# A change to a kernel

A Trainium2 kernel in raw Bass. Each change is traced through the code before it is run; then its result is given, and at the end why.

## The inputs

From the reference program:

~~~python
kernel_name = 'mk_hybrid_d1_jaxref_r8_2bd4e3'
~~~

The reference program's inputs, by name, type and shape:

~~~text
L0_attn_a_x: float32 [4, 512, 256]
L0_attn_a_w_qkv: float32 [256, 768]
L0_attn_a_b_qkv: float32 [768]
L0_attn_a_pool_q: float32 [4, 256]
L0_attn_a_w_lm_qkv: float32 [256, 768]
L0_attn_a_b_lm_qkv: float32 [768]
L0_attn_a_w_lm_out: float32 [256, 256]
L0_attn_a_b_lm_out: float32 [256]
L0_attn_a_w_l2t_q: float32 [256, 256]
L0_attn_a_b_l2t_q: float32 [256]
L0_attn_a_w_l2t_out: float32 [256, 256]
L0_attn_a_b_l2t_out: float32 [256]
L0_attn_a_w_lm_kv: float32 [256, 512]
L0_attn_a_b_lm_kv: float32 [512]
L0_attn_a_w_out: float32 [256, 256]
L0_attn_a_b_out: float32 [256]
L0_attn_a_w_gate: float32 [256, 32]
L0_attn_a_b_gate: float32 [32]
L0_attn_b_weight_qkv: float32 [384, 256]
L0_attn_b_weight_proj: float32 [256, 256]
L0_ffn_wg: float32 [8, 256]
L0_ffn_sh_gate: float32 [512, 256]
L0_ffn_sh_up: float32 [512, 256]
L0_ffn_sh_down: float32 [256, 512]
L0_ffn_ex_gate: float32 [8, 512, 256]
L0_ffn_ex_up: float32 [8, 512, 256]
L0_ffn_ex_down: float32 [8, 256, 512]
~~~

## The kernel

This version passes the check below. Parts that the changes do not touch are left out, as marked.

~~~python
from contextlib import ExitStack
import numpy as np
import concourse.bass as bass
from concourse import mybir
F32 = mybir.dt.float32
BF16 = mybir.dt.bfloat16
I32 = mybir.dt.int32
U32 = mybir.dt.uint32
ALU = mybir.AluOpType
ACT = mybir.ActivationFunctionType
AX = mybir.AxisListType
P = 128
B, L, D = 4, 512, 256
T = L // P
NT = B * T
KC = D // P
LN_EPS = 1e-5
# ... lines 18 to 30 left out
SEQ, BATCH = B, L
# ... lines 32 to 35 left out
E, TOPK, FF = 8, 2, 512
NW = E + 1
# ... lines 38 to 44 stand in the diff
    f = np.float32
    inv = (f(1.0) / f(10000.0) ** (np.arange(0, DH, 2, dtype=f) / f(DH))).astype(f)
# ... lines 47 to 87 left out
    tab["tilestart"] = np.broadcast_to(np.arange(ROUTED) * float(P), (P, ROUTED))
# ... lines 89 to 105 left out
def build(nc, x_d, const_d, table_d, wa_d, pq_d, ba_d, ra_d, wb_d, pb_d, wg_d, we_d, out_d):
    with ExitStack() as ctx:
        x = ctx.enter_context(nc.sbuf_tensor("x", [P, NT, D], F32))
# ... lines 109 to 119 stand in the diff
def table(stage, name, rows=slice(0, P)):
    off, n = TABLE_AT[name]
    return stage[rows, off:off + n]
def attention_a(nc, x, cst, mean, rstd, bank, x_d, const_d, table_d, wa_d, pq_d, ba_d, ra_d, slots_x):
    with ExitStack() as ctx:
        def sb(name, shape, dt=F32):
            return ctx.enter_context(nc.sbuf_tensor(name, shape, dt))
        def sem(name):
            return ctx.enter_context(nc.semaphore(name))
# ... lines 129 to 141 left out
        st6 = sb("st6", [P, NT, 6])
        mv = sb("mv", [P, NT, 2])
        newton = sb("newton", [P, 2, NT])
        xn = sb("xn", [P, T, D])
# ... lines 146 to 188 left out
        stage = kd[:, :, :, :, :].rearrange("p a b c d -> p (a b c d)").bitcast(F32)
# ... lines 190 to 210 left out
        ident = const(cst, "ident")
# ... lines 212 to 222 left out
        def _(sp):
            xv = x_d.rearrange("b (t p) d -> b p t d", p=P)
            for b in range(B):
                sp.dma_start(x[:, b * T:(b + 1) * T, :], xv[b]).then_inc(d_x[b], 16)
                if b == 0:
                    sp.dma_start(cst[:, :], const_d).then_inc(d_w, 16)
                    sp.dma_start(stage[:, 0:TABLE.shape[1]], table_d).then_inc(d_w, 16)
                    sp.dma_start(rb[:, :], ra_d).then_inc(d_w, 16)
                    sp.dma_start(ba[:, :], ba_d).then_inc(d_w, 16)
# ... lines 232 to 238 stand in the diff
        def _(pool):
            pool.memset(zero[:, :], 0.0).then_inc(c_zero, 1)
# ... lines 241 to 245 left out
            with pool.Fori(0, B) as b:
                pool.wait_ge(batch_open, b + 1)
                for t in range(T):
                    pool.wait_ge(xn_ready, b * T + t + 1)
# ... lines 250 to 404 left out
                def step(ins):
                    count[0] += 1
                    link(ins, b, PER, count[0])
# ... lines 408 to 610 left out
        def _(pe):
            def mm(out, lhs, rhs, start=True, stop=True):
                return pe.matmul(out, lhs, rhs, start=start, stop=stop, skip_group_check=True)
            pe.wait_ge(d_w, 96)
            pe.wait_ge(c_cast, 9)
            with pe.Fori(0, B) as b:
# ... lines 617 to 772 left out
                def turn(t, hf):
                    pe.wait_ge(d_w, 96)
                    if hf == 0:
                        pe.wait_ge(r_ready, b * T + t + 1)
                    if 2 * t + hf >= 1:
                        pe.wait_ge(ol_ready, b * 16 + 2 * (2 * t + hf))
                    for j in range(4):
                        ins = pe.transpose(bank[6][0:S, j * P:(j + 1) * P], r_sb[:, 4 * hf + j, :], ident)
                    ins.then_inc(r_t, 1)
# ... lines 782 to 854 left out
                for t in range(T):
# ... lines 856 to 860 left out
                    for k in range(KC):
# ... lines 862 to 868 stand in the diff
        def sem(name):
            return ctx.enter_context(nc.semaphore(name))
        wh = sb("wh", [P, 3 * NW, WCOL], BF16)
        wl = sb("wl", [P, 3 * NW, WCOL], BF16)
        stage = sb("stage", [P, 3, WCOL])
# ... lines 874 to 882 stand in the diff
        prob = sb("prob", [P, NT, E])
        key = sb("key", [P, NT, E])
        eq = sb("eq", [P, NT, E])
        pick = sb("pick", [P, 2, NT, E])
        pickb = sb("pickb", [P, NT, E], BF16)
        trib = sb("trib", [P, P], BF16)
        onesb = sb("onesb", [P, P], BF16)
        best = sb("best", [P, 8, NT])
        seg = sb("seg", [P, 4, E])
# ... lines 892 to 896 left out
        weight = sb("weight", [P, 2, NT])
        xs = sb("xs", [P, 2, D])
# ... lines 899 to 904 left out
        ysb = work[:, 4 * FF:4 * FF + 2 * D].rearrange("p (a n) -> p a n", a=2)
# ... lines 906 to 933 stand in the diff
        sstat = sb("sstat", [P, 3, SEQ, NH])
        block = ctx.enter_context(nc.Block())
        def pair(s, t=0):
# ... lines 937 to 942 stand in the diff
            sp.dma_start(wb[:, :, :], wb_d).then_inc(d_b, 16)
# ... lines 944 to 949 stand in the diff
            BEHIND = 5
# ... lines 951 to 1006 stand in the diff
                sp.dma_start(out_v[b], x[:, b * T:(b + 1) * T, :]).then_inc(done, 16)
            sp.wait_ge(done, 16 * B)
        @block.gpsimd
        def _(pool):
            for m in range(3):
# ... lines 1012 to 1055 stand in the diff
                    act.activation(xh[:, par, :, :].rearrange("p k c -> p (k c)"), bank[X][:, 0:D],
                                   ACT.Copy).then_inc(xh_ready, 1)
                def gates(j, par):
                    act.wait_ge(gu, n0 + j + 1)
                    act.activation(sg[:, par, :], bank[G[par]][:, :], ACT.Silu).then_inc(sg_ready, 1)
                def h_high(j, par):
                    act.wait_ge(h_t, n0 + j + 1)
                    act.activation(hTh[:, par, :, :].rearrange("p c t -> p (c t)"), bank[HT][:, :],
# ... lines 1064 to 1097 stand in the diff
                                   ACT.Copy).then_inc(xT_ready, 1)
                def qkv_rows(c):
                    for s in range(SEQ):
                        n = c * SEQ + s
                        if n + 1 < NT:
                            turned_b(n + 1)
                        act.wait_ge(b_qkv, n + 1)
# ... lines 1105 to 1114 stand in the diff
                    for s in range(SEQ):
                        n = c * SEQ + s
                        act.wait_ge(b_ot, n + 1)
                        if n >= 2:
# ... lines 1119 to 1124 stand in the diff
        @block.vector
        def _(dve):
            steps = [0]
            def step(ins):
# ... lines 1129 to 1181 stand in the diff
                step(dve.tensor_reduce(tiles, wv, AX.X, ALU.add))
                bv = wide[:, 0:E * E].rearrange("p (e f) -> p e f", e=E)
                step(dve.tensor_tensor(bv, tiles.unsqueeze(1).broadcast_to([P, E, E]),
# ... lines 1185 to 1194 stand in the diff
                tv = wide[:, :].rearrange("p (j e) -> p j e", e=E)
                step(dve.tensor_tensor(tv, starts.unsqueeze(2).broadcast_to([P, ROUTED, E]),
                                       end.unsqueeze(1).broadcast_to([P, ROUTED, E]), ALU.is_ge))
                step(dve.tensor_reduce(etab_f[:, :], tv, AX.X, ALU.add))
                step(dve.tensor_scalar(etab_f[:, :], etab_f[:, :], float(E - 1), 1.0, ALU.min, ALU.add))
                step(dve.tensor_scalar(etab[:, NT:TILES], etab_f[:, :], 3.0, None, ALU.mult))
# ... lines 1201 to 1218 stand in the diff
                    dve.tensor_tensor(xl[:, par, :, :].rearrange("p k c -> p (k c)"), bank[X][:, 0:D],
                                      xh[:, par, :, :].rearrange("p k c -> p (k c)"), ALU.subtract)\
                       .then_inc(xl_ready, 1)
                def hidden(j, par):
                    dve.wait_ge(sg_ready, n0 + j + 1)
                    dve.tensor_tensor(hh[:, par, :], bank[U[par]][:, :], sg[:, par, :], ALU.mult).then_inc(h_ready, 1)
                def h_low(j, par):
                    dve.wait_ge(hTh_ready, n0 + j + 1)
# ... lines 1227 to 1239 stand in the diff
                            dve.tensor_copy(wh[:, bass.ds(3 * i + m, 1), :], stage[:, m:m + 1, :]).then_inc(w_hi, 1)
                    for par in range(2):
# ... lines 1242 to 1280 stand in the diff
                        for t in range(s + 1):
# ... lines 1282 to 1287 stand in the diff
                    for s in range(SEQ):
                        own = sc[:, pair(s):pair(s) + s + 1, :]
# ... lines 1290 to 1302 left out
                    for s in range(SEQ):
                        for t in range(s + 1):
# ... lines 1305 to 1307 left out
                            dve.tensor_tensor(prod[:, pair(s, t), :].rearrange("p (g r d) -> p g r d", g=NKV, r=4),
                                              vv, pp, ALU.mult).then_inc(b_mul, 1)
# ... lines 1310 to 1317 left out
                    for s in range(SEQ):
                        n = c * SEQ + s
# ... lines 1320 to 1359 stand in the diff
                        pe.wait_ge(xl_ready, n0 + j)
                    pe.wait_ge(xs_in[par], 16 * (layer * PER[par] + (nth if nth is not None else j // 2) + 1))
# ... lines 1362 to 1369 left out
                def gate_up(j, par, e, waits=True):
                    pe.wait_ge(xl_ready, n0 + j + 1)
                    if waits:
                        pe.wait_ge(h_ready, n0 + j - 1)
                    outs = (bank[G[par]][:, :], bank[U[par]][:, :])
                    for k in range(KC):
                        for m in range(2):
                            mm(outs[m], xh[:, par, k, :], weights(e, 0, m, k, FF), k == 0, False)
                            mm(outs[m], xh[:, par, k, :], weights(e, 1, m, k, FF), False, False)
# ... lines 1379 to 1388 stand in the diff
                        ins = mm(bank[Y][:, 0:D], hTl[:, par, c, :], weights(e, 0, 2, c, D), False, c == FC - 1)
                    ins.then_inc(y_ps, 1)
                def turn_hidden(j, par):
                    pe.wait_ge(h_ready, n0 + j + 1)
# ... lines 1393 to 1395 left out
                def expert(j):
                    return pe.snap(pe.value_load(etab[0:1, bass.ds(j, 1)], min_val=0, max_val=3 * E))
                rows_in(0, 0, waits=False)
                rows_in(1, 1)
                pe.wait_ge(w_lo, 3)
# ... lines 1401 to 1420 stand in the diff
                down(j - 2, 0, expert(j - 2))
                turn_hidden(j - 1, 1)
                down(j - 1, 1, expert(j - 1))
                turn_hidden(j, 0)
                down(j, 0, expert(j))
            def attention_b():
                def project(c):
                    for s in range(SEQ):
                        n = c * SEQ + s
                        if n + 1 < NT:
                            turn(NT, n + 1, tile_b(n + 1))
                        pe.wait_ge(xT_ready, NT + n + 1)
                        if n >= 2:
                            pe.wait_ge(b_q, n - 1)
                        for k in range(KC):
                            ins = mm(bank[2 + n % 2][:, 0:QKVB], xT[:, n % 2, k, :], wb[:, k, :], k == 0, k == KC - 1)
                        ins.then_inc(b_qkv, 1)
                turn(NT, 0, tile_b(0))
                project(0)
                for c in range(T):
                    if c + 1 < T:
                        project(c + 1)
                    for s in range(SEQ):
# ... lines 1444 to 1452 left out
                        if n >= 2:
                            pe.wait_ge(b_x, n - 1)
# ... lines 1455 to 1460 left out
def kernel(**inputs):
# ... lines 1462 to 1473 left out
    cols = [bk, bk[swap], bq, bq[swap], blm[0:D], blm[D:2 * D], a["attn_a_b_lm_out"], a["attn_a_b_l2t_q"],
# ... lines 1475 to 1485 left out
    wg = chunks(a["ffn_wg"].T)
# ... lines 1487 to 1498 left out
~~~

## The check

Each version is built for the chip and then run in the instruction-level simulator with its race detector on. The run must end, and the outputs must be finite and agree with the reference within bounds. A version can fail by a data race, a semaphore race, a deadlock, NaN or inf, wrong values, a read of memory that it has not written, or a refusal by the build. The simulator fills memory that was never written with NaN and refuses most reads of bytes that still belong to an earlier tile. The race detector takes semaphore waits and drains, with what follows from them, as order. Queue order serves between TensorE's matmuls and transposes, except in the row-tile case below; on another engine it does not order a compute instruction's write after an earlier compute instruction's read, whatever the distance. It also counts as data races, when nothing orders them, two engines on one PSUM bank and 32-partition quadrant, reads included; two matmuls from different row tiles of one tiling mode into one bank and quadrant; and two Pool instructions in which different Q7 cores both read or both write the same 16 partitions, the cores being counted from each operand's start partition. A wait on an engine's compute instruction covers its earlier compute instructions. Most reads of SBUF or PSUM bytes last written under another tensor's name are refused, padding included.

## Change 1, to the kernel above

~~~diff
--- before.py
+++ after.py
@@ -38,7 +38,7 @@
 FC = FF // P
 ROUTED = (NT * P * TOPK - E) // P + E
 TILES = NT + ROUTED
-SLOTS = TILES * P
+SLOTS = ROUTED * P
 WCOL = KC * FF
 def constants():
     p = np.arange(P)
@@ -109,11 +109,12 @@
         cst = ctx.enter_context(nc.sbuf_tensor("cst", [P, CONST.shape[1]], F32))
         mean = ctx.enter_context(nc.sbuf_tensor("mean", [P, NT], F32))
         rstd = ctx.enter_context(nc.sbuf_tensor("rstd", [P, NT], F32))
+        rows_s = nc.dram_tensor("rows_s", (NT * P, D), F32, kind="Internal").ap()
         slots_x = nc.dram_tensor("slots_x", (SLOTS, D), F32, kind="Internal").ap()
         slots_y = nc.dram_tensor("slots_y", (SLOTS, D), F32, kind="Internal").ap()
         banks = [ctx.enter_context(nc.psum_tensor(f"bank{i}", [P, 512], F32)) for i in range(8)]
         attention_a(nc, x, cst, mean, rstd, banks, x_d, const_d, table_d, wa_d, pq_d, ba_d, ra_d, slots_x)
-        experts_and_attention_b(nc, x, cst, mean, rstd, banks, wb_d, pb_d, wg_d, we_d, slots_x, slots_y, out_d)
+        experts_and_attention_b(nc, x, cst, mean, rstd, banks, wb_d, pb_d, wg_d, we_d, rows_s, slots_x, slots_y, out_d)
 def const(cst, name, rows=slice(0, P)):
     off, n = CONST_AT[name]
     return cst[rows, off:off + n]
@@ -232,7 +233,7 @@
                     sp.dma_start(pq[:, :, :], pq_d).then_inc(d_w, 16)
                     sp.dma_start(w[:, :, :], wa_d).then_inc(d_w, 16)
             sp.wait_ge(c_zero, 1)
-            sp.dma_start(slots_x[NT * P:SLOTS, :].rearrange("(j p) d -> p j d", p=P),
+            sp.dma_start(slots_x.rearrange("(j p) d -> p j d", p=P),
                          zero[:, :].unsqueeze(1).broadcast_to([P, ROUTED, D])).then_inc(x_in, 16)
             sp.wait_ge(x_in, 16)
         @block.gpsimd
@@ -862,7 +863,7 @@
                         ins = mm(bank[4 + t][:, D:2 * D], oT[:, t % 2, k, :], wcol("out", k), k == 0, k == KC - 1)
                     ins.then_inc(y_ps, 1)
 DVE_LINKS_A = 31
-def experts_and_attention_b(nc, x, cst, mean, rstd, bank, wb_d, pb_d, wg_d, we_d, slots_x, slots_y, out_d):
+def experts_and_attention_b(nc, x, cst, mean, rstd, bank, wb_d, pb_d, wg_d, we_d, rows_s, slots_x, slots_y, out_d):
     with ExitStack() as ctx:
         def sb(name, shape, dt=F32):
             return ctx.enter_context(nc.sbuf_tensor(name, shape, dt))
@@ -874,9 +875,11 @@
         wb = sb("wb", [P, KC, QKVB])
         pb = sb("pb", [P, KC, D])
         wg = sb("wg", [P, KC, E])
-        st6 = sb("st6b", [P, NT, 6])
-        mv = sb("mvb", [P, NT, 2])
-        var = sb("var", [P, NT])
+        st6 = sb("st6b", [P, 2 * NT, 6])
+        mv = sb("mvb", [P, 2 * NT, 2])
+        var = sb("var", [P, 2 * NT])
+        mean = sb("meanb", [P, 2 * NT])
+        rstd = sb("rstdb", [P, 2 * NT])
         xn = sb("xnb", [P, NT, D])
         xT = sb("xTb", [P, 2, KC, P])
         oT = sb("oTb", [P, 2, KC, P])
@@ -906,28 +909,28 @@
         hTh = sb("hTh", [P, 2, FC, P], BF16)
         hTl = sb("hTl", [P, 2, FC, P], BF16)
         RING = 4
-        gat = sb("gat", [P, 3, RING, D])
+        gat = sb("gat", [P, 2, RING, D])
         d_stage = [sem(f"d_stage{m}") for m in range(3)]
         y_out = [sem("y_out_even"), sem("y_out_odd")]
         g_in = [sem(f"g_in{r}") for r in range(RING)]
-        s_in = [sem(f"s_in{r}") for r in range(RING)]
         PER = ((TILES + 1) // 2, TILES // 2)
-        d_b, w_hi, w_lo, casts = sem("d_b"), sem("w_hi"), sem("w_lo"), sem("casts")
-        (bstat, bvar, bstd, brs, xn_ready, xn_t, xT_ready, logits, r_sub, r_exp, r_step, pick_ready, ranks, slot_ready,
+        STORED = ((ROUTED + 1) // 2, ROUTED // 2)
+        d_b, shared_added, w_hi, w_lo, casts = sem("d_b"), sem("shared_added"), sem("w_hi"), sem("w_lo"), sem("casts")
+        (bstat, bvar, bstd, brs, xn_t, xT_ready, logits, r_sub, r_exp, r_step, pick_ready, ranks, slot_ready,
          xn_out, scattered) = [sem(n) for n in (
-             "bstat bvar bstd brs bxn_ready bxn_t bxT_ready logits r_sub r_exp r_step pick_ready ranks slot_ready "
+             "bstat bvar bstd brs bxn_t bxT_ready logits r_sub r_exp r_step pick_ready ranks slot_ready "
              "xn_out scattered").split()]
         (xs_t, xh_ready, xl_ready, gu, sg_ready, h_ready, h_t, hTh_ready, hTl_ready, y_ps, y_ready,
          combined) = [sem(n) for n in (
              "xs_t xh_ready xl_ready gu sg_ready h_ready h_t hTh_ready hTl_ready by_ps by_ready "
              "combined").split()]
+        xn_ready = [sem(f"bxn_ready{i}") for i in range(3)]
         xs_in = [sem("xs_in_even"), sem("xs_in_odd")]
         (b_qkv, b_q, b_mul, b_sub, b_exp, b_p, b_o, b_ot, b_oT, b_y, b_x, b_step, b_pool) = [sem(n) for n in (
             "b_qkv b_q b_mul b_sub b_exp b_p b_o b_ot b_oT b_y b_x b_step b_pool").split()]
-        done = sem("done")
+        done, brs_r = sem("done"), sem("brs_r")
         ident = const(cst, "ident")
         X, G, U, HT, Y = 0, (1, 2), (3, 4), 5, 6
-        FULL = NT * P
         qkv = stage[:, :, :].rearrange("p a b -> p (a b)").rearrange("p (c s n) -> p c s n", c=2, s=SEQ)
         prod = work[:, :].rearrange("p (a n) -> p a n", a=NPAIR)
         sc = sb("scb", [P, NPAIR, NH])
@@ -937,6 +940,8 @@
             return s * (s + 1) // 2 + t
         def tile_b(n):
             return (n % SEQ) * T + n // SEQ
+        def tile_moe(layer, n):
+            return n if layer == 0 else tile_b(n)
         @block.sync
         def _(sp):
             sp.dma_start(wg[:, :, :], wg_d).then_inc(d_b, 16)
@@ -944,6 +949,7 @@
             sp.dma_start(pb[:, :, :], pb_d).then_inc(d_b, 16)
             for m in range(3):
                 sp.dma_start(stage[:, m, :], we_d[0, m]).then_inc(d_stage[m], 16)
+            shared_rows = rows_s.rearrange("(j p) d -> j p d", p=P)
             rows_x = slots_x.rearrange("(j p) d -> j p d", p=P)
             rows_y = slots_y.rearrange("(j p) d -> j p d", p=P)
             we_v = we_d.rearrange("e m p n -> (e m) p n")
@@ -951,56 +957,46 @@
             assert E == NT // 2
             for layer in range(2):
                 first = layer == 0
-                for t in range(NT):
-                    sp.wait_ge(xn_ready, layer * 2 * NT + t + 1)
-                    sp.dma_start(rows_x[t], xn[:, t, :]).then_inc(xn_out, 16)
+                for n in range(NT):
+                    t = tile_moe(layer, n)
+                    sp.wait_ge(xn_ready[2 * layer], n + 1)
+                    sp.dma_start(shared_rows[t], xn[:, t, :]).then_inc(xn_out, 16)
                 sp.wait_ge(xn_out, (layer + 1) * 16 * NT)
-                def load(j, par):
-                    sp.dma_start(xs[:, par, :], rows_x[j]).then_inc(xs_in[par], 16)
+                def load(j, par, routed):
+                    sp.dma_start(xs[:, par, :], rows_x[j - NT] if routed else shared_rows[j]).then_inc(xs_in[par], 16)
                 def store(j, par):
-                    sp.wait_ge(y_ready, layer * TILES + j + 1)
-                    sp.dma_start(rows_y[j], ysb[:, par, :]).then_inc(y_out[par], 16)
+                    sp.wait_ge(y_ready, layer * ROUTED + j - NT + 1)
+                    sp.dma_start(rows_y[j - NT], ysb[:, par, :]).then_inc(y_out[par], 16)
                 for par in range(2):
                     if layer:
                         sp.wait_ge(xs_t, layer * TILES)
-                    load(par, par)
-                def tiles_of(i):
+                    load(par, par, False)
+                def tiles_of(i, routed):
                     for par in range(2):
                         sp.wait_ge(xs_t, layer * TILES + 2 * i + par - 1)
-                        load(2 * i + par, par)
-                        if not isinstance(i, int) or 2 * i + par >= BEHIND:
+                        load(2 * i + par, par, routed)
+                        if routed and (not isinstance(i, int) or 2 * i + par - BEHIND >= NT):
                             store(2 * i + par - BEHIND, 1 - par)
                 def weights_of(e):
                     for m in range(3):
                         sp.wait_ge(w_hi, 3 * e - 2 + m)
                         sp.wait_ge(w_lo, 3 * e - 2 + m)
                         sp.dma_start(stage[:, m, :], we_v[3 * e + m]).then_inc(d_stage[m], 16)
-                for i in (1, 2):
-                    tiles_of(i)
-                    if first:
-                        weights_of(i)
-                with sp.Fori(3, NT // 2) as i:
-                    tiles_of(i)
+                with sp.Fori(1, NT // 2) as i:
+                    tiles_of(i, False)
                     if first:
                         weights_of(i)
                 if first:
                     weights_of(E)
                 sp.wait_ge(scattered, (layer + 1) * 32 * NT)
-                with sp.Fori(NT // 2, TILES // 2) as i:
-                    tiles_of(i)
+                for i in range(NT // 2, NT // 2 + 3):
+                    tiles_of(i, True)
+                with sp.Fori(NT // 2 + 3, TILES // 2) as i:
+                    tiles_of(i, True)
                 sp.wait_ge(xs_t, layer * TILES + TILES - 2)
-                load(TILES - 1, 0)
+                load(TILES - 1, 0, True)
                 for j in range(TILES - 1 - BEHIND, TILES):
                     store(j, j % 2)
-                for t in range(NT):
-                    if t == 0:
-                        for par in range(2):
-                            sp.wait_ge(y_out[par], (layer + 1) * 16 * PER[par])
-                    if t >= RING:
-                        sp.wait_ge(combined, layer * NT + t - RING + 1)
-                    elif layer:
-                        sp.wait_ge(combined, layer * NT)
-                    sp.dma_start(gat[:, 2, t % RING, :], rows_y[t]).then_inc(s_in[t % RING], 16)
             out_v = out_d.rearrange("b (t p) d -> b p t d", p=P)
             for b in range(B):
                 sp.wait_ge(combined, NT + (b + 1) * T)
@@ -1012,44 +1008,47 @@
                 pool.wait_ge(w_hi, m + 1)
                 pool.tensor_tensor(wl[:, m, :], stage[:, m, :], wh[:, m, :], ALU.subtract).then_inc(w_lo, 1)
             for layer in range(2):
-                pool.wait_ge(slot_ready, layer + 1)
-                pool.wait_ge(xn_ready, layer * 2 * NT + NT)
-                for t in range(NT):
+                def scatter(t):
                     for k in range(2):
                         pool.indirect_dma_start(slots_x, bass.IndirectOffsetOnAxis(ap=slot_i[:, k, t:t + 1], axis=0),
                                                 xn[:, t, :], None).then_inc(scattered, 16)
-                if layer == 0:
-                    with pool.Fori(1, NW) as e:
+                for e in range(1, NW):
+                    if layer == 0:
                         for m in range(3):
                             pool.wait_ge(w_hi, 3 * e + m + 1)
-                            pool.tensor_tensor(wl[:, bass.ds(3 * e + m, 1), :], stage[:, m:m + 1, :],
-                                               wh[:, bass.ds(3 * e + m, 1), :], ALU.subtract).then_inc(w_lo, 1)
+                            pool.tensor_tensor(wl[:, 3 * e + m, :], stage[:, m, :], wh[:, 3 * e + m, :],
+                                               ALU.subtract).then_inc(w_lo, 1)
+                    if e == 1:
+                        pool.wait_ge(slot_ready, layer + 1)
+                        pool.wait_ge(xn_ready[2 * layer], NT)
+                    for t in range(3 * (e - 1), min(3 * e, NT)):
+                        scatter(t)
                 for par in range(2):
-                    pool.wait_ge(y_out[par], (layer + 1) * 16 * PER[par])
-                for t in range(NT):
-                    if t >= RING:
-                        pool.wait_ge(combined, layer * NT + t - RING + 1)
+                    pool.wait_ge(y_out[par], (layer + 1) * 16 * STORED[par])
+                for n in range(NT):
+                    t = tile_b(n) if layer == 0 else n
+                    if n >= RING:
+                        pool.wait_ge(combined, layer * NT + n - RING + 1)
                     for k in range(2):
-                        pool.indirect_dma_start(gat[:, k, t % RING, :], None, slots_y,
+                        pool.indirect_dma_start(gat[:, k, n % RING, :], None, slots_y,
                                                 bass.IndirectOffsetOnAxis(ap=slot_i[:, k, t:t + 1], axis=0))\
-                            .then_inc(g_in[t % RING], 16)
+                            .then_inc(g_in[n % RING], 16)
         @block.scalar
         def _(act):
             act.activation(trib[:, :], const(cst, "tri"), ACT.Copy).then_inc(casts, 1)
             act.activation(onesb[:, :], const(cst, "ones"), ACT.Copy).then_inc(casts, 1)
-            def std(n):
+            def std(n, cols=slice(0, NT)):
                 act.wait_ge(bvar, n + 1)
-                act.activation(var[:, :], var[:, :], ACT.Sqrt).then_inc(bstd, 1)
+                act.activation(var[:, cols], var[:, cols], ACT.Sqrt).then_inc(bstd, 1)
             def turned(n0):
                 for t in range(NT):
                     act.wait_ge(xn_t, n0 + t + 1)
                     act.activation(xT[:, t % 2, :, :].rearrange("p k c -> p (k c)"), bank[t % 2][:, 0:D],
                                    ACT.Copy).then_inc(xT_ready, 1)
             def moe(layer):
-                std(2 * layer)
+                if layer == 0:
+                    std(0)
                 turned(layer * 2 * NT)
-                act.wait_ge(r_sub, layer + 1)
-                act.activation(prob[:, :, :], prob[:, :, :], ACT.Exp).then_inc(r_exp, 1)
                 n0 = layer * TILES
                 def x_high(j, par):
                     act.wait_ge(xs_t, n0 + j + 1)
@@ -1064,34 +1063,38 @@
                                    ACT.Copy).then_inc(hTh_ready, 1)
                 def rows_out(j, par, nth):
                     act.wait_ge(y_ps, n0 + j + 1)
-                    if not isinstance(nth, int) or layer * PER[par] + nth:
-                        act.wait_ge(y_out[par], 16 * (layer * PER[par] + nth))
+                    if not isinstance(nth, int) or layer * STORED[par] + nth:
+                        act.wait_ge(y_out[par], 16 * (layer * STORED[par] + nth))
                     act.activation(ysb[:, par, :], bank[Y][:, 0:D], ACT.Copy).then_inc(y_ready, 1)
                 x_high(0, 0)
                 x_high(1, 1)
+                act.wait_ge(r_sub, layer + 1)
+                act.activation(prob[:, :, :], prob[:, :, :], ACT.Exp).then_inc(r_exp, 1)
                 gates(0, 0)
                 x_high(2, 0)
                 gates(1, 1)
                 h_high(0, 0)
-                def pair_of_tiles(i):
+                def pair_of_tiles(i, out):
                     for par in range(2):
                         j = 2 * i + par
                         x_high(j + 1, 1 - par)
-                        rows_out(j - 2, par, i - 1)
+                        if out:
+                            rows_out(j - 2, par, i - 1 - NT // 2)
                         gates(j, par)
                         h_high(j - 1, 1 - par)
-                pair_of_tiles(1)
-                with act.Fori(2, TILES // 2) as i:
-                    pair_of_tiles(i)
-                j = TILES - 1
-                rows_out(j - 2, 0, j // 2 - 1)
+                with act.Fori(1, NT // 2 + 1) as i:
+                    pair_of_tiles(i, False)
+                pair_of_tiles(NT // 2 + 1, True)
+                with act.Fori(NT // 2 + 2, TILES // 2) as i:
+                    pair_of_tiles(i, True)
+                j, last = TILES - 1, ROUTED // 2
+                rows_out(j - 2, 0, last - 1)
                 gates(j, 0)
                 h_high(j - 1, 1)
-                rows_out(j - 1, 1, j // 2 - 1)
+                rows_out(j - 1, 1, last - 1)
                 h_high(j, 0)
-                rows_out(j, 0, j // 2)
+                rows_out(j, 0, last)
             def attention_b():
-                std(1)
                 def turned_b(n):
                     act.wait_ge(xn_t, NT + n + 1)
                     act.activation(xT[:, n % 2, :, :].rearrange("p k c -> p (k c)"), bank[n % 2][:, 0:D],
@@ -1105,10 +1108,12 @@
                         if s == 0 and c >= 2:
                             act.wait_ge(b_mul, 2 * (c - 1) * NPAIR)
                         act.activation(qkv[:, c % 2, s, :], bank[2 + n % 2][:, 0:QKVB], ACT.Copy).then_inc(b_q, 1)
+                std(1, slice(0, SEQ))
                 turned_b(0)
                 qkv_rows(0)
                 for c in range(T):
                     if c + 1 < T:
+                        std(2 * c + 2, slice((c + 1) * SEQ, (c + 2) * SEQ))
                         qkv_rows(c + 1)
                     act.wait_ge(b_sub, c + 1)
                     act.activation(sc[:, :, :], sc[:, :, :], ACT.Exp, scale=SCALE_B).then_inc(b_exp, 1)
@@ -1119,6 +1124,10 @@
                             act.wait_ge(b_y, n - 1)
                         act.activation(oT[:, n % 2, :, :].rearrange("p k c -> p (k c)"), bank[4 + n % 2][:, 0:D],
                                        ACT.Copy).then_inc(b_oT, 1)
+                    if c + 1 < T:
+                        std(2 * c + 3, slice(NT + c * SEQ, NT + (c + 1) * SEQ))
+                    else:
+                        std(2 * T, slice(NT + c * SEQ, NT + (c + 1) * SEQ))
             moe(0)
             attention_b()
             moe(1)
@@ -1129,53 +1138,62 @@
                 steps[0] += 1
                 ins.then_inc(r_step, 1)
                 dve.wait_ge(r_step, steps[0])
-            def statistics(n, ready):
-                for t in range(NT):
-                    ready(t)
-                    dve.bn_stats(st6[:, t, :], x[:, t, :]).then_inc(bstat, 1)
-                for t in range(NT):
-                    dve.wait_ge(bstat, n * 2 * NT + t + 1)
-                    dve.bn_aggr(mv[:, t, :], st6[:, t, :]).then_inc(bstat, 1)
-                dve.wait_ge(bstat, (n + 1) * 2 * NT)
-                dve.tensor_copy(mean[:, :], mv[:, :, 0]).then_inc(brs, 1)
-                dve.tensor_scalar(var[:, :], mv[:, :, 1], LN_EPS, None, ALU.add).then_inc(bvar, 1)
-                dve.wait_ge(bstd, n + 1)
-                dve.reciprocal(rstd[:, :], var[:, :]).then_inc(brs, 1)
-                dve.wait_ge(brs, 2 * n + 2)
-            def normalised(t):
-                dve.tensor_scalar(xn[:, t, :], x[:, t, :], mean[:, t:t + 1], rstd[:, t:t + 1], ALU.subtract,
-                                  ALU.mult).then_inc(xn_ready, 1)
-            def router(layer):
+            stats = [0, 0]
+            def row_statistics(col, tile):
+                stats[0] += 1
+                dve.bn_stats(st6[:, col, :], x[:, tile, :]).then_inc(bstat, 1)
+            def variances(cols):
+                dve.wait_ge(bstat, stats[0])
+                for col in cols:
+                    stats[0] += 1
+                    dve.bn_aggr(mv[:, col, :], st6[:, col, :]).then_inc(bstat, 1)
+                dve.wait_ge(bstat, stats[0])
+                sl = slice(cols[0], cols[-1] + 1)
+                dve.tensor_copy(mean[:, sl], mv[:, sl, 0]).then_inc(brs, 1)
+                dve.tensor_scalar(var[:, sl], mv[:, sl, 1], LN_EPS, None, ALU.add).then_inc(bvar, 1)
+            def normalised(cols, tiles, which):
+                sl = slice(cols[0], cols[-1] + 1)
+                stats[1] += 1
+                dve.wait_ge(bstd, stats[1])
+                dve.wait_ge(brs, stats[1])
+                dve.reciprocal(rstd[:, sl], var[:, sl]).then_inc(brs_r, 1)
+                dve.wait_ge(brs_r, stats[1])
+                for col, tile in zip(cols, tiles):
+                    dve.tensor_scalar(xn[:, tile, :], x[:, tile, :], mean[:, col:col + 1], rstd[:, col:col + 1],
+                                      ALU.subtract, ALU.mult).then_inc(xn_ready[which], 1)
+            lg = bank[7][:, 0:NT * E].rearrange("p (t e) -> p t e", e=E)
+            rk = bank[7][:, P:P + (NT + 1) * E].rearrange("p (t e) -> p t e", e=E)
+            cnt, tiles, base, end = (seg[:, i, :] for i in range(4))
+            starts = const(cst, "tilestart")
+            def over(a):
+                return a.unsqueeze(2).broadcast_to([P, NT, E])
+            def router_probabilities(layer):
                 dve.wait_ge(logits, layer + 1)
-                lg = bank[7][:, 0:NT * E].rearrange("p (t e) -> p t e", e=E)
-                def over(a):
-                    return a.unsqueeze(2).broadcast_to([P, NT, E])
                 step(dve.tensor_reduce(best[:, 0, :], lg, AX.X, ALU.max))
                 dve.tensor_tensor(prob[:, :, :], lg, over(best[:, 0, :]), ALU.subtract).then_inc(r_sub, 1)
                 dve.wait_ge(r_exp, layer + 1)
                 step(dve.tensor_reduce(best[:, 1, :], prob[:, :, :], AX.X, ALU.add))
                 step(dve.reciprocal(best[:, 2, :], best[:, 1, :]))
                 step(dve.tensor_tensor(prob[:, :, :], prob[:, :, :], over(best[:, 2, :]), ALU.mult))
+                router_pick(0)
+                step(dve.scalar_tensor_tensor(prob[:, :, :], pick[:, 0, :, :], -2.0, prob[:, :, :], ALU.mult, ALU.add))
+            def router_pick(k):
                 iota = const(cst, "iota8").unsqueeze(1).broadcast_to([P, NT, E])
-                for k in range(2):
-                    step(dve.tensor_reduce(best[:, 3 + k, :], prob[:, :, :], AX.X, ALU.max))
-                    step(dve.tensor_tensor(eq[:, :, :], prob[:, :, :], over(best[:, 3 + k, :]), ALU.is_equal))
-                    step(dve.scalar_tensor_tensor(key[:, :, :], eq[:, :, :], float(-E), iota, ALU.mult, ALU.add))
-                    step(dve.tensor_reduce(best[:, 5, :], key[:, :, :], AX.X, ALU.min))
-                    step(dve.tensor_tensor(pick[:, k, :, :], key[:, :, :], over(best[:, 5, :]), ALU.is_equal))
-                    if k == 0:
-                        step(dve.scalar_tensor_tensor(prob[:, :, :], pick[:, 0, :, :], -2.0, prob[:, :, :],
-                                                      ALU.mult, ALU.add))
+                step(dve.tensor_reduce(best[:, 3 + k, :], prob[:, :, :], AX.X, ALU.max))
+                step(dve.tensor_tensor(eq[:, :, :], prob[:, :, :], over(best[:, 3 + k, :]), ALU.is_equal))
+                step(dve.scalar_tensor_tensor(key[:, :, :], eq[:, :, :], float(-E), iota, ALU.mult, ALU.add))
+                step(dve.tensor_reduce(best[:, 5, :], key[:, :, :], AX.X, ALU.min))
+                step(dve.tensor_tensor(pick[:, k, :, :], key[:, :, :], over(best[:, 5, :]), ALU.is_equal))
+            def router_weights(layer):
+                router_pick(1)
                 dve.tensor_tensor(pickb[:, :, :], pick[:, 0, :, :], pick[:, 1, :, :], ALU.add).then_inc(pick_ready, 1)
                 step(dve.tensor_tensor(best[:, 6, :], best[:, 3, :], best[:, 4, :], ALU.add))
                 step(dve.reciprocal(best[:, 7, :], best[:, 6, :]))
                 for k in range(2):
                     step(dve.tensor_tensor(weight[:, k, :], best[:, 3 + k, :], best[:, 7, :], ALU.mult))
+            def router_bases(layer):
                 dve.wait_ge(ranks, layer + 1)
-                rk = bank[7][:, P:P + (NT + 1) * E].rearrange("p (t e) -> p t e", e=E)
-                cnt, tiles, base, end = (seg[:, i, :] for i in range(4))
                 step(dve.tensor_copy(cnt, rk[:, NT, :]))
-                starts = const(cst, "tilestart")
                 wv = wide[:, 0:E * NT].rearrange("p (e j) -> p e j", e=E)
                 step(dve.tensor_tensor(wv, cnt.unsqueeze(2).broadcast_to([P, E, NT]),
                                        starts[:, 0:NT].unsqueeze(1).broadcast_to([P, E, NT]), ALU.is_gt))
@@ -1185,10 +1203,11 @@
                                        const(cst, "tri8").rearrange("p (e f) -> p e f", e=E), ALU.mult))
                 step(dve.tensor_reduce(base, bv, AX.X, ALU.add))
                 step(dve.tensor_tensor(end, base, tiles, ALU.add))
-                step(dve.tensor_scalar(base, base, float(P), float(FULL), ALU.mult, ALU.add))
+                step(dve.tensor_scalar(base, base, float(P), None, ALU.mult))
                 step(dve.tensor_scalar(end, end, float(P), None, ALU.mult))
                 step(dve.tensor_tensor(eq[:, :, :], rk[:, 0:NT, :], base.unsqueeze(1).broadcast_to([P, NT, E]),
                                        ALU.add))
+            def router_slots(layer):
                 for k in range(2):
                     step(dve.tensor_tensor(key[:, :, :], eq[:, :, :], pick[:, k, :, :], ALU.mult))
                     step(dve.tensor_reduce(slot_f[:, k, :], key[:, :, :], AX.X, ALU.add))
@@ -1201,18 +1220,14 @@
                 dve.tensor_copy(slot_i[:, :, :], slot_f[:, :, :]).then_inc(slot_ready, 1)
             def moe(layer):
                 if layer == 0:
-                    statistics(0, lambda t: None)
-                else:
-                    dve.wait_ge(b_x, NT)
-                    statistics(2, lambda t: None)
-                for t in range(NT):
-                    normalised(t)
-                if layer == 0:
+                    for t in range(NT):
+                        row_statistics(t, t)
+                    variances(range(NT))
+                    normalised(range(NT), range(NT), 0)
                     step(dve.memset(etab[:, 0:NT], 0))
                     for m in range(3):
                         dve.wait_ge(d_stage[m], 16)
                         dve.tensor_copy(wh[:, m, :], stage[:, m, :]).then_inc(w_hi, 1)
-                router(layer)
                 n0 = layer * TILES
                 def x_low(j, par):
                     dve.wait_ge(xh_ready, n0 + j + 1)
@@ -1227,13 +1242,22 @@
                     dve.tensor_tensor(hTl[:, par, :, :].rearrange("p c t -> p (c t)"), bank[HT][:, :],
                                       hTh[:, par, :, :].rearrange("p c t -> p (c t)"), ALU.subtract)\
                        .then_inc(hTl_ready, 1)
+                def add_shared(j):
+                    dve.wait_ge(y_ps, n0 + j + 1)
+                    if isinstance(j, int):
+                        tile, out = x[:, j, :], bank[Y][:, 0:D]
+                    else:
+                        tile, out = x[:, bass.ds(j, 1), :], bank[Y][:, 0:D].unsqueeze(1)
+                    dve.tensor_tensor(tile, out, tile, ALU.add).then_inc(shared_added, 1)
                 x_low(0, 0)
                 x_low(1, 1)
+                router_probabilities(layer)
                 hidden(0, 0)
                 x_low(2, 0)
+                router_weights(layer)
                 hidden(1, 1)
                 h_low(0, 0)
-                def pair_of_tiles(i, split):
+                def pair_of_tiles(i, split, shared, routing=False):
                     if split:
                         for m in range(3):
                             dve.wait_ge(d_stage[m], 16 * i + 16)
@@ -1242,39 +1266,47 @@
                         j = 2 * i + par
                         x_low(j + 1, 1 - par)
                         hidden(j, par)
+                        if shared:
+                            add_shared(j - 2)
                         h_low(j - 1, 1 - par)
-                if layer == 0:
-                    with dve.Fori(1, NW) as i:
-                        pair_of_tiles(i, True)
-                    with dve.Fori(NW, TILES // 2) as i:
-                        pair_of_tiles(i, False)
-                else:
-                    with dve.Fori(1, TILES // 2) as i:
-                        pair_of_tiles(i, False)
+                        if routing:
+                            (router_bases, router_slots)[par](layer)
+                pair_of_tiles(1, layer == 0, True, routing=True)
+                with dve.Fori(2, NT // 2 + 1) as i:
+                    pair_of_tiles(i, layer == 0, True)
+                with dve.Fori(NT // 2 + 1, TILES // 2) as i:
+                    pair_of_tiles(i, False, False)
                 j = TILES - 1
                 hidden(j, 0)
                 h_low(j - 1, 1)
                 h_low(j, 0)
-                for t in range(NT):
-                    nth = layer * (NT // RING) + t // RING + 1
-                    dve.wait_ge(g_in[t % RING], 32 * nth)
-                    dve.wait_ge(s_in[t % RING], 16 * nth)
-                    step(dve.tensor_tensor(x[:, t, :], gat[:, 2, t % RING, :], x[:, t, :], ALU.add))
-                    for k in range(2):
-                        ins = dve.scalar_tensor_tensor(x[:, t, :], gat[:, k, t % RING, :], weight[:, k, t:t + 1],
-                                                       x[:, t, :], ALU.mult, ALU.add)
-                        if k == 0:
-                            step(ins)
-                    ins.then_inc(combined, 1)
+            def combine(layer, n, t):
+                dve.wait_ge(g_in[n % RING], 32 * (layer * (NT // RING) + n // RING + 1))
+                for k in range(2):
+                    ins = dve.scalar_tensor_tensor(x[:, t, :], gat[:, k, n % RING, :], weight[:, k, t:t + 1],
+                                                   x[:, t, :], ALU.mult, ALU.add)
+                    if k == 0:
+                        step(ins)
+                ins.then_inc(combined, 1)
             def attention_b():
-                def ready(t):
-                    dve.wait_ge(combined, t + 1)
-                statistics(1, ready)
-                for n in range(NT):
-                    normalised(tile_b(n))
+                def columns(c, half):
+                    return range(half * NT + c * SEQ, half * NT + (c + 1) * SEQ)
+                def chunk_tiles(c):
+                    return [tile_b(c * SEQ + s) for s in range(SEQ)]
+                def combine_chunk(c):
+                    for s in range(SEQ):
+                        combine(0, c * SEQ + s, tile_b(c * SEQ + s))
+                    for s in range(SEQ):
+                        dve.wait_ge(combined, c * SEQ + s + 1)
+                        row_statistics(c * SEQ + s, tile_b(c * SEQ + s))
+                    variances(columns(c, 0))
+                combine_chunk(0)
+                normalised(columns(0, 0), chunk_tiles(0), 1)
                 def head(a):
                     return a.rearrange("p (g n) -> p g n", g=NKV)
                 for c in range(T):
+                    if c + 1 < T:
+                        combine_chunk(c + 1)
                     dve.wait_ge(b_q, (c + 1) * SEQ)
                     for s in range(SEQ):
                         q = head(qkv[:, c % 2, s, :])[:, :, 0:64].rearrange("p g (r d) -> p g r d", d=HD)
@@ -1282,6 +1314,10 @@
                             k = head(qkv[:, c % 2, t, :])[:, :, 64:80].unsqueeze(2).broadcast_to([P, NKV, 4, HD])
                             dve.tensor_tensor(prod[:, pair(s, t), :].rearrange("p (g r d) -> p g r d", g=NKV, r=4),
                                               q, k, ALU.mult).then_inc(b_mul, 1)
+                    if c:
+                        normalised(columns(c - 1, 1), chunk_tiles(c - 1), 2)
+                    if c + 1 < T:
+                        normalised(columns(c + 1, 0), chunk_tiles(c + 1), 1)
                     dve.wait_ge(b_mul, (2 * c + 1) * NPAIR)
                     step(dve.tensor_reduce(sc[:, :, :].rearrange("p a h -> p (a h)"),
                                            prod[:, :, :].rearrange("p a (h d) -> p (a h) d", d=HD), AX.X, ALU.add))
@@ -1320,40 +1356,49 @@
                         dve.wait_ge(b_y, n + 1)
                         dve.tensor_tensor(x[:, s * T + c, :], bank[6 + n % 2][:, 0:D], x[:, s * T + c, :],
                                           ALU.add).then_inc(b_x, 1)
+                    for s in range(SEQ):
+                        dve.wait_ge(b_x, c * SEQ + s + 1)
+                        row_statistics(NT + c * SEQ + s, s * T + c)
+                    variances(columns(c, 1))
+                normalised(columns(T - 1, 1), chunk_tiles(T - 1), 2)
             moe(0)
             attention_b()
             moe(1)
+            for t in range(NT):
+                combine(1, t, t)
         @block.tensor
         def _(pe):
             def mm(out, lhs, rhs, start=True, stop=True):
                 return pe.matmul(out, lhs, rhs, start=start, stop=stop, skip_group_check=True)
-            def turn(n0, t, tile=None):
-                pe.wait_ge(xn_ready, n0 + t + 1)
+            def turn(n0, t, tile):
+                pe.wait_ge(xn_ready[n0 // NT], t + 1)
                 if n0 + t >= 2:
                     pe.wait_ge(xT_ready, n0 + t - 1)
                 for k in range(KC):
                     ins = pe.transpose(bank[t % 2][:, k * P:(k + 1) * P],
-                                       xn[:, t if tile is None else tile, k * P:(k + 1) * P], ident)
+                                       xn[:, tile, k * P:(k + 1) * P], ident)
                 ins.then_inc(xn_t, 1)
             pe.wait_ge(d_b, 48)
             pe.wait_ge(casts, 2)
             def moe(layer):
                 t0 = layer * 2 * NT
-                turn(t0, 0)
-                for t in range(NT):
-                    if t + 1 < NT:
-                        turn(t0, t + 1)
-                    pe.wait_ge(xT_ready, t0 + t + 1)
+                turn(t0, 0, tile_moe(layer, 0))
+                for n in range(NT):
+                    if n + 1 < NT:
+                        turn(t0, n + 1, tile_moe(layer, n + 1))
+                    pe.wait_ge(xT_ready, t0 + n + 1)
+                    t = tile_moe(layer, n)
                     for k in range(KC):
-                        ins = mm(bank[7][:, t * E:(t + 1) * E], xT[:, t % 2, k, :], wg[:, k, :], k == 0, k == KC - 1)
+                        ins = mm(bank[7][:, t * E:(t + 1) * E], xT[:, n % 2, k, :], wg[:, k, :], k == 0, k == KC - 1)
                 ins.then_inc(logits, 1)
-                pe.wait_ge(pick_ready, layer + 1)
-                mm(bank[7][:, P:P + NT * E], trib[:, :], pickb[:, :, :].rearrange("p t e -> p (t e)"), True, False)
-                for s in range(1, NT + 1):
-                    n = (NT + 1 - s) * E
-                    ins = mm(bank[7][:, P + s * E:P + s * E + n], onesb[:, :],
-                             pickb[:, :, :].rearrange("p t e -> p (t e)")[:, 0:n], False, s == NT)
-                ins.then_inc(ranks, 1)
+                def rank():
+                    pe.wait_ge(pick_ready, layer + 1)
+                    mm(bank[7][:, P:P + NT * E], trib[:, :], pickb[:, :, :].rearrange("p t e -> p (t e)"), True, False)
+                    for s in range(1, NT + 1):
+                        n = (NT + 1 - s) * E
+                        ins = mm(bank[7][:, P + s * E:P + s * E + n], onesb[:, :],
+                                 pickb[:, :, :].rearrange("p t e -> p (t e)")[:, 0:n], False, s == NT)
+                    ins.then_inc(ranks, 1)
                 n0 = layer * TILES
                 def rows_in(j, par, waits=True, nth=None):
                     if waits:
@@ -1379,10 +1424,13 @@
                         for m in range(2):
                             ins = mm(outs[m], xl[:, par, k, :], weights(e, 0, m, k, FF), False, k == KC - 1)
                     ins.then_inc(gu, 1)
-                def down(j, par, e, waits=True):
+                def down(j, par, e, shared=False):
                     pe.wait_ge(hTl_ready, n0 + j + 1)
-                    if waits:
-                        pe.wait_ge(y_ready, n0 + j)
+                    if not isinstance(j, int) or layer or j > 0:
+                        if shared or isinstance(j, int) and j == NT:
+                            pe.wait_ge(shared_added, layer * NT + j)
+                        else:
+                            pe.wait_ge(y_ready, layer * ROUTED + j - NT)
                     for c in range(FC):
                         mm(bank[Y][:, 0:D], hTh[:, par, c, :], weights(e, 0, 2, c, D), c == 0, False)
                         mm(bank[Y][:, 0:D], hTh[:, par, c, :], weights(e, 1, 2, c, D), False, False)
@@ -1401,20 +1449,23 @@
                 gate_up(0, 0, 0, waits=False)
                 rows_in(2, 0)
                 gate_up(1, 1, 0, waits=False)
+                rank()
                 turn_hidden(0, 0)
-                def pair_of_tiles(i, shared):
+                def pair_of_tiles(i, shared, shared_down=False):
                     for par in range(2):
                         j = 2 * i + par
                         rows_in(j + 1, 1 - par, nth=i + par)
                         gate_up(j, par, 0 if shared else expert(j))
-                        down(j - 2, par, 0 if shared else expert(j - 2), waits=not isinstance(j, int) or j > 2 or layer > 0)
+                        down(j - 2, par, 0 if shared_down else expert(j - 2), shared_down)
                         turn_hidden(j - 1, 1 - par)
-                pair_of_tiles(1, True)
+                pair_of_tiles(1, True, True)
                 with pe.Fori(2, NT // 2) as i:
-                    pair_of_tiles(i, True)
+                    pair_of_tiles(i, True, True)
                 pe.wait_ge(w_lo, 3 * NW)
                 pe.wait_ge(slot_ready, layer + 1)
-                with pe.Fori(NT // 2, TILES // 2) as i:
+                pair_of_tiles(NT // 2, False, True)
+                pair_of_tiles(NT // 2 + 1, False)
+                with pe.Fori(NT // 2 + 2, TILES // 2) as i:
                     pair_of_tiles(i, False)
                 j = TILES - 1
                 gate_up(j, 0, expert(j))
~~~

### Trace

1. The hunks in order.
- `SLOTS` becomes `ROUTED * P`.
- `rows_s` is a new DRAM tensor for the shared tiles, and the zero fill now covers all of `slots_x`.
- `experts_and_attention_b` takes `rows_s`. `st6b`, `mvb` and `var` grow to 2*NT columns, and new `meanb` and `rstdb` shadow the arguments.
- `gat` loses one plane, `s_in` is gone, and `STORED`, `shared_added` and `brs_r` are new. `xn_ready` becomes three semaphores.
- SP: shared rows go to `rows_s`, stores cover routed tiles only, and the load loops are resplit.
- Pool: scatters are interleaved with the `wl` splits, and the gather order is changed in layer 0.
- ACT: `Exp` moves later, `rows_out` runs for routed tiles only, and `std` is called per chunk in attention.
- DVE: statistics and normalisation go per chunk, the router is split into parts, and `add_shared` and `combine` are new.
- PE: `turn` uses `xn_ready[n0 // NT]`, `rank()` moves, and `down` waits change.

2. Constants. NT = 16, SEQ = 4, T = 4, E = 8. ROUTED = (4096-8)//128 + 8 = 39 and TILES = 55. SLOTS = 4992, which is 39 tiles. The fill view `(j p) d` has j = 39, matching the broadcast `[P, ROUTED, D]`. With `FULL` removed, the slot base starts at 0 and `rows_x[j - NT]` runs 0 to 38. These agree.

3. Do the stores and their waits count right? With i = 8, 9, 10 unrolled, 2i+par-5 reaches 16 first at i = 10, par = 1, giving `store(16, 0)`. The loop 11..26 ends at store 48, and the tail stores 49..54. That is 39 stores, 20 even and 19 odd, equal to `STORED`. On ACT, pairs 1..8 skip `rows_out` for tiles 0..15, and pair 9 calls `rows_out(16, 0, 0)`. `store(16)` waits `y_ready` >= 1. This matches.

4. Do `shared_added` and `down` agree? In layer 0 PE pair 1 runs `down(0)` with no `shared_added` wait, then `down(1)` with `shared_added` >= 1. DVE pair 1 runs `add_shared(0)` after `hidden(2)`, waiting `y_ps` >= 1. DVE pairs 1..8 add tiles 0..15. `down(16)` is an int j == NT and waits `shared_added` >= 16; `down(17)` waits `y_ready` >= 1. Bank Y is therefore freed before each rewrite.

5. Can the router placement stall moe(0)? PE goes `gate_up(0)`, `rows_in(2)`, `gate_up(1)`, `rank()`, where it waits `pick_ready`. DVE goes `x_low(0)`, `x_low(1)`, `router_probabilities`, `hidden(0)`, `x_low(2)`, `router_weights`. `r_exp` comes from ACT after `x_high(1)`, which needs only the transposes of rows 0 and 1. `x_low(2)` needs `x_high(2)`, which follows `gates(0)`, and PE supplies both before `rank()`. `router_bases` waits `ranks`, which PE gives before `turn_hidden(0)`. No cycle. Whether `wide` shares bytes with a live expert buffer cannot be told, since its declaration is left out.

6. Can Pool stall the weights? At e = 1 it writes w_lo 4..6, then waits `slot_ready` 1. DVE gives that at the end of pair 1, whose weight split needs only `d_stage` 32. SP sends that load after w_hi and w_lo 1..3. The `weights_of(2)` wait on w_lo 4..6 is met before Pool blocks. Scatters cover t = 0..15 by e = 6. SP waits `scattered` 512 only after `weights_of(8)`, which needs w_lo 22..24 from Pool's e = 7; Pool reaches it. This closes.

7. Is `xn` safe when attention_b rewrites it? DVE first waits `g_in`, which Pool's gathers raise after `y_out`. Those stores come after SP's `scattered` wait, so the scatter reads of `xn` are finished. SP's `xn_out` wait covers the row stores.

8. Now attention_b on DVE, by hand. `combine_chunk(0)` handles n = 0..3 and `variances` raises `bvar` to 2. ACT `std(1, slice(0, SEQ))` raises `bstd` to 2. `normalised(columns(0, 0), chunk_tiles(0), 1)` raises `xn_ready[1]` to 4. In the loop at c = 0, `combine_chunk(1)` raises only statistics semaphores and `combined`. Then comes `dve.wait_ge(b_q, (c + 1) * SEQ)`, that is b_q >= 4. The next increment of `xn_ready[1]` is `normalised(columns(c + 1, 0), chunk_tiles(c + 1), 1)`, printed after this wait and after the q·k multiplies.

9. Can b_q reach 4? PE runs `turn(NT, 0, tile_b(0))` and `project(0)`. The body of `project` has no hunk: `if n + 1 < NT: turn(NT, n + 1, tile_b(n + 1))` stands before the matmul of n.
- n = 0: turn 1 waits `xn_ready[1]` >= 2, then matmul 0.
- n = 1: turn 2 waits >= 3.
- n = 2: turn 3 waits >= 4, then matmul 2 brings `b_qkv` to 3.
- n = 3: turn 4 executes `pe.wait_ge(xn_ready[n0 // NT], t + 1)` with n0 = 16, t = 4, so `xn_ready[1]` >= 5.
It holds 4. Matmul 3 stands behind this wait in PE's stream, so `b_qkv` stays at 3.

10. Does ACT offer another way to b_q = 4? `qkv_rows(0)` at s = 3 calls `turned_b(4)` first, waiting `xn_t` >= 21, and then waits `b_qkv` >= 4. PE issues neither increment. The fourth `b_q` is never given. ACT also keeps `std(2, ...)` for chunk 1 behind `qkv_rows(0)`, so even the deviation that chunk 1's `normalised` needs (`bstd` >= 3) is unavailable. The cycle is DVE on `b_q` 4, PE on `xn_ready[1]` 5, and `xn_ready[1]` 5 behind DVE's own wait.

11. Could anything else raise `xn_ready[1]`? `normalised(..., 0)` and `normalised(..., 2)` raise indices 0 and 2. `which` = 1 appears in two calls only: chunk 0 before the loop and chunk c+1 after the b_q wait. Nothing breaks the cycle. It depends on no data and no timing.

12. Remaining places. In `combine`, the add after `add_shared` on the same x tile is ordered by `g_in`, through `y_out`, `y_ready` and PE's `shared_added` wait. `rstdb` is read after the `brs_r` wait and `meanb` after `brs`. The second-half `std` indices 2c+3 and the last `std(2 * T)` = 8 follow the DVE order of variances. `add_shared` has one PSUM and one SBUF tensor input, which is legal. SBUF shrinks by 4 KiB in `gat` against under 2 KiB of new columns.

13. Weighing. No earlier race appears in the printed moe(0) lines; the only unseen risk there is the placement of `wide`. The one-tile lookahead in `project` crosses the chunk boundary at n = 3, while the new chunked normalisation delivers chunk 1 only after all of chunk 0's `b_q`. The forecast is a certain deadlock in attention_b at c = 0.

Verdict before the run: it deadlocks (chance of passing: 3 in 100).

### Result

The version deadlocked.

~~~text
DeadlockException: Deadlock detected!
simulate(): machine quiescent with 27 timeline(s) still parked — deadlock:
  core 0 I-2151: parked on SemWait { wait: SyncWait { sync_type: semaphore, id: 230, ant_name: Some("bxn_ready2"), wait_mode: sem_ge_imm, wait_value: Some(1), wait_reg: None }, receive_overhead_ns: 0 }
  core 0 I-2539: parked on SemWait { wait: SyncWait { sync_type: semaphore, id: 227, ant_name: Some("combined"), wait_mode: sem_ge_imm, wait_value: Some(9), wait_reg: None }, receive_overhead_ns: 8 }
  core 0 I-2939: parked on SemWait { wait: SyncWait { sync_type: semaphore, id: 205, ant_name: Some("bxn_t"), wait_mode: sem_ge_imm, wait_value: Some(21), wait_reg: None }, receive_overhead_ns: 8 }
[cut]
~~~

## Trying a fix

Steps 8 to 11 found this fault: "bxn_t" 21 is ACT at `turned_b(4)`; "bxn_ready2" 1 and "combined" 9 are starved behind DVE. The message is cut. Chunk-local lookahead on PE and ACT suffices; `moe(1)` also needs a wait before its early logits overwrite bank 7.

~~~diff
--- before.py
+++ after.py
@@ -1101,7 +1101,8 @@
                                    ACT.Copy).then_inc(xT_ready, 1)
                 def qkv_rows(c):
+                    turned_b(c * SEQ)
                     for s in range(SEQ):
                         n = c * SEQ + s
-                        if n + 1 < NT:
+                        if s + 1 < SEQ:
                             turned_b(n + 1)
                         act.wait_ge(b_qkv, n + 1)
@@ -1110,5 +1111,4 @@
                         act.activation(qkv[:, c % 2, s, :], bank[2 + n % 2][:, 0:QKVB], ACT.Copy).then_inc(b_q, 1)
                 std(1, slice(0, SEQ))
-                turned_b(0)
                 qkv_rows(0)
                 for c in range(T):
@@ -1384,4 +1384,6 @@
                 t0 = layer * 2 * NT
                 turn(t0, 0, tile_moe(layer, 0))
+                if layer:
+                    pe.wait_ge(b_x, NT)
                 for n in range(NT):
                     if n + 1 < NT:
@@ -1477,7 +1479,8 @@
             def attention_b():
                 def project(c):
+                    turn(NT, c * SEQ, tile_b(c * SEQ))
                     for s in range(SEQ):
                         n = c * SEQ + s
-                        if n + 1 < NT:
+                        if s + 1 < SEQ:
                             turn(NT, n + 1, tile_b(n + 1))
                         pe.wait_ge(xT_ready, NT + n + 1)
@@ -1487,5 +1490,4 @@
                             ins = mm(bank[2 + n % 2][:, 0:QKVB], xT[:, n % 2, k, :], wb[:, k, :], k == 0, k == KC - 1)
                         ins.then_inc(b_qkv, 1)
-                turn(NT, 0, tile_b(0))
                 project(0)
                 for c in range(T):
~~~

Chunk 0 now needs only `xn_ready[1]` 4, so `b_q` reaches 4 before chunk 1's normalisation. The `xn_t` and `xT_ready` counts keep their order. Chunked `xn_ready[2]` no longer covers DVE's last read of bank 7; the `b_x` wait of 16 does, and PE has issued every `b_y` by then. The remaining risk is a race or count in `moe(1)`, which the deadlock kept from running, or in left-out lines. Chance of passing: 82 in 100.

The patched version passed the check.

The pass confirms that chunk-local lookahead cures the deadlock; the patched version was not run on a chip. It gives up the early turn across chunks. "`moe(1)` also needs a wait" is false: logits wait for `xT_ready` 33, which ACT raises after `std(2 * T)`, whose `bvar` 9 follows all 16 `b_x`. That wait only holds PE's second turn longer.

## Why change 1 failed

The deciding rule comes from the code: a wait that can be met only by an instruction behind a result of the waiter is never met if that result itself stands behind the wait in the waiter's stream. Before the change, `for n in range(NT): normalised(tile_b(n))` ran ahead of the chunk loop and fed the same lookahead. A chip would hang too, because the Trainium skill's page on debugging hangs names unsatisfiable semaphore waits as a cause of kernel hangs.

The trace in hindsight. The cause was reached; steps 9 and 10 decided it.

Step 8 has false words. It says `combine_chunk(1)` "raises only statistics semaphores and `combined`"; `combine` also runs `step(ins)` for k = 0, which raises `r_step`, four times in that chunk. The cycle is untouched by this.

Step 5 left the placement of `wide` open because its declaration is left out. The likely Pool wait on `combined` places the stop after moe(0), and the patched version passes without changing that code.

To carry over. When a producer that filled all tiles before a loop is moved to work per chunk inside it, recount each consumer's lookahead at the end of a chunk. Check that the increment it waits for does not stand behind a wait of the producer for results that the consumer gives only after that lookahead.
